# A change to a kernel

A Trainium2 kernel in Tile for eight cores. Each change is traced through the code before it is run; then its result is given, and at the end why.

## The reference

~~~python
import numpy as np
import jax
import jax.numpy as jnp
def _softmax(x, axis=-1):
    return jax.nn.softmax(x, axis=axis)
def _gelu(x):
    return jax.nn.gelu(x, approximate=True)
def _silu(x):
    return jax.nn.silu(x)
def _sigmoid(x):
    return jax.nn.sigmoid(x)
def _layernorm(x, axis=-1, eps=1e-05):
    m = jnp.mean(x, axis=axis, keepdims=True)
    v = jnp.var(x, axis=axis, keepdims=True)
    return (x - m) / jnp.sqrt(v + eps)
def _scatter_add(tgt, idx, src, axis=0):
    return tgt.at[idx].add(src)
def _segment_sum(src, seg, n):
    return jax.ops.segment_sum(src, seg, n)
kernel_name = 'mk_flamingo_gated_d1_seqx_r4_629428'
def setup_float32(seed: int=0):
    np.random.seed(seed)
    _w = jnp.asarray
    def _rec_inputs():
        import jax
        import jax.numpy as jnp
        _rk = jax.random.key(0)
        x = -0.0002928 + 1 * jax.random.normal(jax.random.fold_in(_rk, 1), (32, 256, 256), jnp.float32)
        _lenS = 256 - jax.random.randint(jax.random.fold_in(_rk, 7), (32,), 0, max(1, 256 // 4) + 1, jnp.int32)
        _lenS2 = 77 - jax.random.randint(jax.random.fold_in(_rk, 8), (32,), 0, max(1, 77 // 4) + 1, jnp.int32)
        _ctx_2048P = jax.random.normal(jax.random.fold_in(_rk, 11), (32, 16, 512), jnp.float32)
        _ctx_2048c = jax.random.dirichlet(jax.random.fold_in(_rk, 511), 0.3 * jnp.ones((16,), jnp.float32), (32, 77))
        _ctx_2048t = jnp.einsum('bsk,bkd->bsd', _ctx_2048c, _ctx_2048P)
        _ctx_2048t = _ctx_2048t * jax.lax.rsqrt(jnp.mean(jnp.square(_ctx_2048t)) + 1e-12) * 0.953939
        ctx_2048 = -0.000514642 + 1.00011 * (_ctx_2048t + 0.3 * jax.random.normal(jax.random.fold_in(_rk, 611), (32, 77, 512), jnp.float32))
        _g = jax.random.normal(jax.random.fold_in(_rk, 9001), (2, 1), jnp.float32)
        _g = jnp.sign(_g) * jnp.maximum(jnp.abs(_g), 1.0) + (_g == 0) * 1.0
        g_xattn = _g[0]
        g_ffn = _g[1]
        return (x, ctx_2048, g_xattn, g_ffn)
    x, ctx_2048, g_xattn, g_ffn = _rec_inputs()
    def _L0_xattn_setup():
        import jax, jax.numpy as jnp
        import numpy as np
        NUM_HEADS = 16
        key = jax.random.key(0)
        ks = jax.random.split(key, 5)
        dim = 256
        B, N, N_c = (4, 256, 64)
        x = jax.random.normal(ks[0], (B, N, dim), dtype=jnp.float32)
        context = jax.random.normal(ks[1], (B, N_c, 2 * dim), dtype=jnp.float32)
        w_qkv = jax.random.normal(ks[2], (3 * dim, dim), dtype=jnp.float32) * 0.02
        w_proj = jax.random.normal(ks[3], (dim, dim), dtype=jnp.float32) * 0.02
        b_proj = jax.random.normal(ks[4], (dim,), dtype=jnp.float32) * 0.02
        return {'x': x, 'context': context, 'w_qkv': w_qkv, 'w_proj': w_proj, 'b_proj': b_proj}
    _L0_xattn_all = _L0_xattn_setup()
    _L0_xattn_in = {k: v for k, v in _L0_xattn_all.items() if k in ('w_qkv', 'w_proj', 'b_proj')}
    del _L0_xattn_all
    def _L0_ffn_setup():
        import jax, jax.numpy as jnp
        import numpy as np
        NUM_EXPERTS = 8
        TOP_K = 2
        CAPACITY_FACTOR = 1.25
        key = jax.random.key(0)
        k1, k2, k3, k4, k5 = jax.random.split(key, 5)
        B, S, H, I, E = (4, 512, 256, 1024, NUM_EXPERTS)
        return {'hidden_states': jax.random.normal(k1, (B, S, H), dtype=jnp.float32), 'router_gate': jax.random.normal(k2, (H, E), dtype=jnp.float32) * 0.02, 'gate_w': jax.random.normal(k3, (E, H, I), dtype=jnp.float32) * 0.02, 'up_w': jax.random.normal(k4, (E, H, I), dtype=jnp.float32) * 0.02, 'down_w': jax.random.normal(k5, (E, I, H), dtype=jnp.float32) * 0.02}
    _L0_ffn_all = _L0_ffn_setup()
    _L0_ffn_in = {k: v for k, v in _L0_ffn_all.items() if k in ('router_gate', 'gate_w', 'up_w', 'down_w')}
    del _L0_ffn_all
    return {'x': x, 'ctx_2048': ctx_2048, 'g_xattn': g_xattn, 'g_ffn': g_ffn, 'L0_xattn_w_qkv': _L0_xattn_in['w_qkv'], 'L0_xattn_w_proj': _L0_xattn_in['w_proj'], 'L0_xattn_b_proj': _L0_xattn_in['b_proj'], 'L0_ffn_router_gate': _L0_ffn_in['router_gate'], 'L0_ffn_gate_w': _L0_ffn_in['gate_w'], 'L0_ffn_up_w': _L0_ffn_in['up_w'], 'L0_ffn_down_w': _L0_ffn_in['down_w']}
def reference_float32(x, ctx_2048, g_xattn, g_ffn, L0_xattn_w_qkv, L0_xattn_w_proj, L0_xattn_b_proj, L0_ffn_router_gate, L0_ffn_gate_w, L0_ffn_up_w, L0_ffn_down_w):
    import jax
    import jax.numpy as jnp
    def _L0_xattn_ref(x, context, w_qkv, w_proj, b_proj):
        import jax, jax.numpy as jnp
        import numpy as np
        NUM_HEADS = 16
        B, N, C = x.shape
        H = NUM_HEADS
        D = C // H
        scale = D ** (-0.5)
        qkv = (x @ w_qkv.T).reshape(B, N, 3, H, D).transpose(2, 0, 3, 1, 4)
        q, k, v = (qkv[0], qkv[1], qkv[2])
        N_c = context.shape[1]
        kv = context.reshape(B, N_c, 2, H, D).transpose(2, 0, 3, 1, 4)
        extra_k, extra_v = (kv[0], kv[1])
        k = jnp.concatenate([extra_k, k], axis=2)
        v = jnp.concatenate([extra_v, v], axis=2)
        dtype = q.dtype
        attn = jnp.einsum('bhnd,bhmd->bhnm', q * scale, k).astype(jnp.float32)
        attn = jax.nn.softmax(attn, axis=-1).astype(dtype)
        out = jnp.einsum('bhnm,bhmd->bhnd', attn, v)
        out = out.transpose(0, 2, 1, 3).reshape(B, N, C)
        return out @ w_proj.T + b_proj
    def _L0_ffn_ref(hidden_states, router_gate, gate_w, up_w, down_w):
        import jax, jax.numpy as jnp
        import numpy as np
        NUM_EXPERTS = 8
        TOP_K = 2
        CAPACITY_FACTOR = 1.25
        B, S, H = hidden_states.shape
        E = router_gate.shape[1]
        K = TOP_K
        x = hidden_states.reshape(-1, H)
        T = x.shape[0]
        cap = int(CAPACITY_FACTOR * ((T * K + E - 1) // E))
        probs = jax.nn.softmax(x @ router_gate, axis=-1)
        topw, topi = jax.lax.top_k(probs, K)
        topw = topw / (topw.sum(-1, keepdims=True) + 1e-09)
        gates = jnp.zeros((T, E), x.dtype).at[jnp.arange(T)[:, None], topi].set(topw)
        top_g, tok_idx = jax.lax.top_k(gates.T, cap)
        xe = x[tok_idx]
        h = jax.nn.silu(jnp.einsum('ech,ehi->eci', xe, gate_w)) * jnp.einsum('ech,ehi->eci', xe, up_w)
        ye = jnp.einsum('eci,eih->ech', h, down_w) * top_g[..., None]
        out = jnp.zeros_like(x).at[tok_idx.reshape(-1)].add(ye.reshape(-1, H))
        return out.reshape(B, S, H)
    x = x + jnp.tanh(g_xattn[0]) * _L0_xattn_ref(_layernorm(x, axis=-1), ctx_2048, L0_xattn_w_qkv, L0_xattn_w_proj, L0_xattn_b_proj)
    x = x + jnp.tanh(g_ffn[0]) * _L0_ffn_ref(_layernorm(x, axis=-1), L0_ffn_router_gate, L0_ffn_gate_w, L0_ffn_up_w, L0_ffn_down_w)
    return x
_drawn_inputs = setup_float32
def setup_float32(seed=0):
    import zlib
    import numpy as np
    out = dict(_drawn_inputs(seed))
    spreads = {}
    factors = {'L0_xattn_w_qkv': 8.0,
     'L0_xattn_b_proj': 3.784,
     'L0_ffn_router_gate': 8.693,
     'ctx_2048': 8.0,
     'L0_ffn_gate_w': 2.671}
    for name, (base, spread) in spreads.items():
        noise = np.random.default_rng([zlib.crc32(name.encode()), seed]).standard_normal(out[name].shape)
        drawn = base * np.exp(spread * noise) if base else spread * noise
        out[name] = jnp.asarray(drawn.astype(out[name].dtype))
    for name, factor in factors.items():
        out[name] = (out[name] * factor).astype(out[name].dtype)
    return out
def setup_inputs():
    return {k: jnp.asarray(v).astype(jnp.bfloat16) for k, v in setup_float32(0).items()}
def reference(**inputs):
    out = reference_float32(**{k: v.astype(jnp.float32) for k, v in inputs.items()})
    return jax.tree.map(lambda v: v.astype(jnp.bfloat16), out)
~~~

## The kernel

This version passes the check below. Parts that the changes do not touch are left out, as marked.

~~~python
import concourse.bass as bass
import concourse.tile as tile
from concourse import mybir
BF = mybir.dt.bfloat16
F32 = mybir.dt.float32
I32 = mybir.dt.int32
U32 = mybir.dt.uint32
AF = mybir.ActivationFunctionType
ALU = mybir.AluOpType
AX = mybir.AxisListType
ALL = [list(range(8))]
MESH = ("core_a", "core_b", "hbm")
NB, NQ, NCX, NH = 4, 256, 77, 16
# ... lines 14 to 19 stand in the diff
    nc = tc.nc
    x, ctx = ins["x"], ins["ctx_2048"]
    wqkv, wproj, bproj = ins["L0_xattn_w_qkv"], ins["L0_xattn_w_proj"], ins["L0_xattn_b_proj"]
    rgate, gw, uw, dw = ins["L0_ffn_router_gate"], ins["L0_ffn_gate_w"], ins["L0_ffn_up_w"], ins["L0_ffn_down_w"]
    out = outs[0]
    xd = [nc.dram_tensor(f"xd{h}", [8 * 512, ROW], I32) for h in range(2)]
    y2 = [nc.dram_tensor(f"y2{h}", [1024, 256], BF) for h in range(2)]
    from contextlib import ExitStack
    es = ExitStack()
    cs = es.enter_context(tc.tile_pool(name="cs", bufs=1))
    wk = es.enter_context(tc.tile_pool(name="wk", bufs=2))
    psm = es.enter_context(tc.tile_pool(name="psm", bufs=1, space=bass.MemoryType.PSUM))
    prs = ExitStack()
    ats = ExitStack()
    at = ats.enter_context(tc.tile_pool(name="at", bufs=1))
    aw = ats.enter_context(tc.tile_pool(name="aw", bufs=2))
    pr = prs.enter_context(tc.tile_pool(name="pr", bufs=1, side="right"))
    bigs = [psm.tile([128, 2, 512], F32, name=f"bg{i}") for i in range(2)]
    ones_ = [psm.tile([128, 512], F32, name=f"ms{i}") for i in range(4)]
    kinds = {"big": bigs, "sco": ones_[0:2], "misc": ones_[2:4], "gu": None}
    turn = {k: 0 for k in kinds}
    turn["sg"] = 0
    def take(kind, tiles):
        turn[kind] += 1
        return tiles[turn[kind] % len(tiles)]
    def bigt():
        return take("big", bigs)
    def bank(kind, shape, dt):
        t = take(kind, kinds[kind])[:]
        if dt != F32:
            t = t.bitcast(dt)
        n = 1
        for d in shape[1:]:
            n *= d
        t = t[:, 0:n]
        if len(shape) == 3:
            t = t.rearrange("p (a b) -> p a b", a=shape[1])
        return t
    def misc(shape, dt):
        return bank("misc", shape, dt)
    def sco(shape, dt):
        return bank("sco", shape, dt)
    xb = cs.tile([128, 8, 256], BF, name="xb")
    wqn = pr.tile([128, 6, 256], BF, name="wqn")
    wpn = pr.tile([128, 2, 256], BF, name="wpn")
    cx = pr.tile([128, NB, 512], BF, name="cx")
    gb = cs.tile([1, 2], BF, name="gb")
    bp = cs.tile([1, 256], BF, name="bp")
    rg = cs.tile([128, 2, 8], BF, name="rg")
    nc.sync.dma_start(out=xb[:, 0:2], in_=x[0:1].rearrange("b (q p) c -> p (b q) c", p=128))
    nc.scalar.dma_start(out=gb[:, 0:1], in_=ins["g_xattn"][:].unsqueeze(0))
    nc.scalar.dma_start(out=gb[:, 1:2], in_=ins["g_ffn"][:].unsqueeze(0))
    nc.sync.dma_start(out=wqn[:], in_=wqkv[:, :].rearrange("(m p) c -> p m c", p=128))
    nc.sync.dma_start(out=xb[:, 2:8], in_=x[1:4].rearrange("b (q p) c -> p (b q) c", p=128))
    nc.sync.dma_start(out=cx[0:NCX], in_=ctx[:, :, :].rearrange("b s d -> s b d"))
    nc.scalar.dma_start(out=bp[:], in_=bproj[:].unsqueeze(0))
    nc.sync.dma_start(out=wpn[:], in_=wproj[:, :].rearrange("(m p) c -> p m c", p=128))
    nc.scalar.dma_start(out=rg[:], in_=rgate[:, :].rearrange("(k p) e -> p k e", p=128))
    gt = cs.tile([1, 2], F32, name="gt")
    nc.scalar.activation(gt[:], gb[:], AF.Tanh)
    NE = 6
    def load_expert(pool, e):
        g = pool.tile([128, 2, 1024], BF, name=f"wg{e}")
        u = pool.tile([128, 2, 1024], BF, name=f"wu{e}")
        d = pool.tile([128, 8, 256], BF, name=f"wd{e}")
        nc.sync.dma_start(out=g[:], in_=gw[e].rearrange("(k p) i -> p k i", p=128))
        nc.sync.dma_start(out=u[:], in_=uw[e].rearrange("(k p) i -> p k i", p=128))
        nc.sync.dma_start(out=d[:], in_=dw[e].rearrange("(k p) c -> p k c", p=128))
        return g, u, d
    ident = cs.tile([128, 128], BF, name="ident")
    upper = cs.tile([128, 128], BF, name="upper")
    ones = cs.tile([128, 128], BF, name="ones")
    mhalf = cs.tile([128, 8], F32, name="mhalf")
    onef = cs.tile([1, 128], F32, name="onef")
    wqT = pr.tile([128, 2, 4, 4, 32], BF, name="wqT")
    wkT = pr.tile([128, 2, 4, 4, 32], BF, name="wkT")
    nc.vector.memset(wqT[:], 0.0)
    nc.vector.memset(wkT[:], 0.0)
    nc.vector.memset(onef[:], 1.0)
    nc.gpsimd.memset(ones[:], 1.0)
    nc.gpsimd.affine_select(out=ident[:], in_=ones[:], compare_op=ALU.is_equal, fill=0.0, base=0, pattern=[[-1, 128]], channel_multiplier=1)
    nc.gpsimd.memset(mhalf[:], -0.5)
    cp = pr.tile([128, NB, 16, 32], BF, name="cp")
    nc.gpsimd.memset(cp[:], 0.0)
    for g in range(4):
        nc.gpsimd.memset(cp[:, :, 4 * g:4 * g + 4, 16 + g:17 + g], 1.0)
    V = [at.tile([128, 3, 16, 17], BF, name=f"V{b}") for b in range(NB)]
    for b in range(NB):
        nc.gpsimd.memset(V[b][:, :, :, 16:17], 1.0)
    NMP = 3
    mpad = [at.tile([128, 4, 32], BF, name=f"mpad{i}") for i in range(NMP)]
    for i in range(NMP):
        nc.gpsimd.memset(mpad[i][:], 0.0)
    oc = cs.tile([128, 4, 1], F32, name="oc")
    nc.vector.tensor_reduce(out=oc[:, :, 0], in_=ident[:].rearrange("p (j d) -> p d j", d=32)[:, 16:20], axis=AX.X, op=ALU.add)
    x1 = cs.tile([128, 8, 256], F32, name="x1")
    xnT = pr.tile([128, 2, 1024], BF, name="xnT")
    qT = at.tile([128, 4, 1024], BF, name="qT")
    kT = [at.tile([128, 4, 336], BF, name=f"kT{b}") for b in range(NB)]
    wvT = pr.tile([128, 2, 256], BF, name="wvT")
    wpT = at.tile([128, 2, 256], BF, name="wpT")
    tg = cs.tile([128, 2], F32, name="tg")
    def norm_scales(srcs, pool, name):
        n = len(srcs)
        st = pool.tile([128, n, 6], F32, name="st" + name, bufs=1)
        mv = pool.tile([128, n, 2], F32, name="mv" + name, bufs=1)
        for i, s in enumerate(srcs):
            nc.vector.bn_stats(st[:, i], s)
        for i in range(n):
            nc.vector.bn_aggr(mv[:, i], st[:, i])
        nc.vector.tensor_scalar(mv[:, :, 1:2], mv[:, :, 1:2], 1e-5, None, ALU.add)
        nc.gpsimd.tensor_tensor(mv[:, :, 1], mv[:, :, 1], mhalf[:, 0:n], ALU.pow)
        return mv
    def weights(ms):
        for m in ms:
            pt = misc([128, 2, 128], BF)
            for k in range(2):
                nc.tensor.transpose(pt[:, k], wqn[:, m, k * 128:(k + 1) * 128], ident[:])
            src = pt[:].rearrange("p k (g j d) -> p k g j d", g=2, j=4)
            if m < 2:
                for k in range(2):
                    nc.scalar.mul(wqT[:, k, 2 * m:2 * m + 2, :, 0:16], src[:, k], 0.25)
            elif m < 4:
                for k in range(2):
                    nc.vector.tensor_copy(wkT[:, k, 2 * (m - 2):2 * (m - 2) + 2, :, 0:16], src[:, k])
            else:
                nc.scalar.copy(wvT[:, :, (m - 4) * 128:(m - 3) * 128], pt[:])
    def weights_proj():
        for m in range(2):
            pt = misc([128, 2, 128], BF)
            for k in range(2):
                nc.tensor.transpose(pt[:, k], wpn[:, m, k * 128:(k + 1) * 128], ident[:])
            nc.scalar.copy(wpT[:, :, m * 128:(m + 1) * 128], pt[:])
    def normed(b, mv, i0):
        pt = misc([128, 2, 2, 128], BF) if False else bank("misc", [128, 512], BF).rearrange("p (k q n) -> p k q n", k=2, q=2)
        for qt in range(2):
            t = 2 * b + qt
            xn = aw.tile([128, 256], BF, name="xn")
            nc.vector.tensor_scalar(xn[:], xb[:, t], mv[:, i0 + qt, 0:1], mv[:, i0 + qt, 1:2], ALU.subtract, ALU.mult)
            for k in range(2):
                nc.tensor.transpose(pt[:, k, qt], xn[:, k * 128:(k + 1) * 128], ident[:])
        nc.scalar.copy(xnT[:, :, b * 256:(b + 1) * 256].rearrange("p k (q n) -> p k q n", q=2), pt)
    def prep_ctx(b):
        nc.vector.tensor_copy(cp[0:NCX, b, :, 0:16], cx[0:NCX, b, 0:256].rearrange("p (h d) -> p h d", d=16))
        pt = misc([128, 4, 80], BF)
        for g in range(4):
            nc.tensor.transpose(pt[:, g, 0:NCX], cp[0:NCX, b, 4 * g:4 * g + 4].rearrange("p j d -> p (j d)"), ident[0:NCX, 0:NCX])
        nc.vector.tensor_copy(kT[b][:, :, 256:256 + NCX], pt[:, :, 0:NCX])
        nc.gpsimd.tensor_copy(V[b][0:NCX, 2, :, 0:16], cx[0:NCX, b, 256:512].rearrange("p (h d) -> p h d", d=16))
    def prep_qk(b, w, isk):
        tk = slice(b * 256, (b + 1) * 256)
        p = bigt()
        for g in range(4):
            for k in range(2):
                nc.tensor.matmul(p[:, g // 2, (g % 2) * 256:(g % 2 + 1) * 256], lhsT=w[:, k, g].rearrange("p j d -> p (j d)"), rhs=xnT[:, k, tk], start=k == 0, stop=k == 1)
        pv = p[:].rearrange("p a (g n) -> p (a g) n", g=2)
        if isk:
            nc.vector.tensor_tensor(kT[b][:, :, 0:256], pv, oc[:].to_broadcast([128, 4, 256]), ALU.add)
        else:
            nc.scalar.copy(qT[:, :, tk], pv)
    def prep_v(b):
        p = sco([128, 2, 256], F32)
        for qt in range(2):
            for k in range(2):
                nc.tensor.matmul(p[:, qt], lhsT=xnT[:, k, b * 256 + qt * 128:b * 256 + (qt + 1) * 128], rhs=wvT[:, k], start=k == 0, stop=k == 1)
        nc.scalar.copy(V[b][:, 0:2, :, 0:16], p[:].rearrange("p t (h d) -> p t h d", d=16))
    qas, pss, pcs = {}, {}, {}
    def s1(b, qt, u):
        t = 2 * b + qt
        tok = slice(t * 128, (t + 1) * 128)
        mp = mpad[u % NMP]
        kb = kT[b]
        for jp in range(2):
            ss = [sco([128, 4, NCX], F32) for _ in range(2)]
            for g in range(4):
                for jj in range(2):
                    r = slice(32 * (2 * jp + jj), 32 * (2 * jp + jj) + 32)
# ... lines 197 to 207 stand in the diff
        pc = aw.tile([128, 2, 2, 512], BF, name="pc")
        pss[u], pcs[u] = ps, pc
        for jp in range(2):
            rr = [slice(32 * (2 * jp + jj), 32 * (2 * jp + jj) + 32) for jj in range(2)]
            for gp in range(2):
                s = bigt()
                for gg in range(2):
                    for kt in range(2):
                        for jj in range(2):
                            c = (gg * 2 + kt) * 128
                            nc.tensor.matmul(s[:, jj, c:c + 128], lhsT=kb[rr[jj], 2 * gp + gg, kt * 128:(kt + 1) * 128], rhs=qa[rr[jj], 2 * gp + gg, :], start=True, stop=True)
                nc.scalar.activation(ps[:, jp, gp], s[:], AF.Exp)
                yield
            s = bigt()
            for g in range(4):
                for jj in range(2):
                    nc.tensor.matmul(s[0:NCX, jj, g * 128:(g + 1) * 128], lhsT=kb[rr[jj], g, 256:256 + NCX], rhs=qa[rr[jj], g, :], start=True, stop=True)
            nc.scalar.activation(pc[0:NCX, jp], s[0:NCX], AF.Exp)
            yield
    def s3(b, qt, u):
        t = 2 * b + qt
        vb, ps, pc = V[b], pss[u], pcs[u]
        o = misc([128, 16, 17], F32)
        for g in range(4):
            for j in range(4):
                h = 4 * g + j
                for kt in range(2):
# ... lines 235 to 261 stand in the diff
    prep_ctx(1)
    prep_qk(1, wqT, 0)
# ... lines 264 to 269 stand in the diff
    nc.gpsimd.iota(iota512[:], pattern=[[512, 8]], base=0, channel_multiplier=0, allow_small_or_imprecise_dtypes=True)
    blank = pr.tile([128, 2, ROW], I32, name="blank")
    nc.gpsimd.memset(blank[:], 0)
    nc.gpsimd.memset(blank[:, :, 128:129], OOB)
    rows = [cs.tile([128, 4, 2, ROW], I32, name=f"row{h}") for h in range(2)]
    for h in range(2):
        nc.gpsimd.iota(rows[h][:, :, :, 128], pattern=[[256, 4], [128, 2]], base=0, channel_multiplier=1)
    sgs = [cs.tile([128, 2, CAP], BF, name=f"sg{i}") for i in range(3)]
    for t in sgs:
        nc.gpsimd.memset(t[:], 0.0)
    W = [load_expert(cs, e) for e in range(3)]
    for h in range(2):
        for e in range(8):
            nc.sync.dma_start(out=xd[h][e * 512:e * 512 + 256, :].rearrange("(c p) w -> p c w", p=128), in_=blank[:])
    W += [load_expert(cs, e) for e in range(3, NE)]
    tgp = misc([128, 2], F32)
    nc.tensor.matmul(tgp[:], lhsT=onef[:], rhs=gt[:], start=True, stop=True)
    nc.vector.tensor_copy(tg[:], tgp[:])
    tbp = misc([128, 256], F32)
    nc.tensor.matmul(tbp[:], lhsT=ones[0:1, :], rhs=bp[:], start=True, stop=True)
    tgb = cs.tile([128, 256], F32, name="tgb")
    nc.vector.tensor_scalar(tgb[:], tbp[:], tg[:, 0:1], None, ALU.mult)
# ... lines 292 to 400 stand in the diff
    every = [[ev.tile([128, 8, 256], BF, name=f"every{h}{i}") for i in range(4)] for h in range(2)]
    gup = [(bigs[0][:, 0], bigs[0][:, 1]), (bigs[1][:, 0], bigs[1][:, 1]), (ones_[0][:], ones_[1][:])]
    turn["gu"] = 0
    seen = set()
# ... lines 405 to 412 stand in the diff
        h, e = items[i]
        xr = fw.tile([128, 2, ROW], I32, name="xr", bufs=5)
        ld = nc.sync.dma_start(out=xr[:], in_=xd[h][e * 512:e * 512 + CAP, :].rearrange("(c p) w -> p c w", p=128))
        after(ld, xdone[h])
        xrs[i] = xr
    def turned(i):
        pt = ones_[2][:].bitcast(BF)[:, 0:512].rearrange("p (k n) -> p k n", k=2)
        for c in range(2):
            xrb = xrs[i][:, c, 0:128].bitcast(BF)
            for k in range(2):
                nc.tensor.transpose(pt[:, k, c * 128:(c + 1) * 128], xrb[:, k * 128:(k + 1) * 128], ident[:])
        xT = fw.tile([128, 2, CAP], BF, name="xeT", bufs=3)
        nc.scalar.copy(xT[:], pt)
        xTs[i] = xT
    def gate_up(i, ip):
        h, e = items[i]
        if ip == 0:
            npe, nact = reg[h]
            r = nc.tensor.shape_register((e % 4) * 2), nc.tensor.shape_register((e % 4) * 2 + 1), nc.scalar.shape_register(e % 4)
            nc.tensor.move_shape([r[0], r[1]], [[(1, npe[e])], [(1, npe[8 + e])]])
            nc.scalar.move_shape([r[2]], [[(1, nact[e]), (CAP, 2)]])
            regs[i] = r
            hTs[i] = fw.tile([128, 8, CAP], BF, name="hT")
        r0, r1, ra = regs[i]
        turn["gu"] += 1
        q = turn["gu"] % 3
        first = ("gu", q) not in seen
        seen.add(("gu", q))
        xT, hT = xTs[i], hTs[i]
        for s in range(2):
            p = gup[q][s]
            w = W[e][s]
            for ii in range(2):
                ic = 2 * ip + ii
                for k in range(2):
                    o, xx = p[:, ii * CAP:(ii + 1) * CAP], xT[:, k]
                    if not first:
                        o, xx = o.shape_from_register(r0), xx.shape_from_register(r0)
                    nc.tensor.matmul(o, lhsT=w[:, k, ic * 128:(ic + 1) * 128], rhs=xx, start=k == 0, stop=k == 1)
        sg = take("sg", sgs)
        nc.scalar.activation(sg[:].shape_from_register(ra), gup[q][0].rearrange("p (a n) -> p a n", a=2).shape_from_register(ra), AF.Silu)
        nc.vector.tensor_tensor(hT[:, 2 * ip:2 * ip + 2], sg[:], gup[q][1].rearrange("p (a n) -> p a n", a=2), ALU.mult)
    def down(i):
        h, e = items[i]
        r1, hT = regs[i][1], hTs[i]
        yp = ones_[3][:].rearrange("p (c n) -> p c n", c=2)
        for c in range(2):
            for ic in range(8):
                o, r = yp[:, c], W[e][2][:, ic]
                if c and i:
                    o, r = o.shape_from_register(r1), r.shape_from_register(r1)
                nc.tensor.matmul(o, lhsT=hT[:, ic, c * 128:(c + 1) * 128], rhs=r, start=ic == 0, stop=ic == 7)
        ys = fw.tile([128, 2, 256], BF, name="ys", bufs=3)
        nc.scalar.copy(ys[:], yp)
        for c in range(2):
            scatter(ydone[h], y2[h], xrs[i][:, c, 128:129].bitcast(U32), ys[:, c], bounds_check=1023, oob_is_err=False)
    def combine(h):
        with tc.collective(replica_groups=ALL, shared_outs=[every[h][i][:] for i in range(4)], sems=4) as cc:
            incs = []
            for i in range(4):
                yt = fw.tile([128, 2, 256], BF, name="yt", bufs=4)
                ld = nc.sync.dma_start(out=yt[:], in_=y2[h][i * 256:(i + 1) * 256, :].rearrange("(k p) c -> p k c", p=128))
                after(ld, ydone[h])
                a = fw.tile([128, 256], F32, name="acc")
                fin = fw.tile([128, 256], BF, name="fin", bufs=4)
                nc.vector.scalar_tensor_tensor(out=a[:], in0=yt[:, 0], scalar=wts[h][:, i, 0:1], in1=x1[:, 2 * i + h], op0=ALU.mult, op1=ALU.add)
                nc.vector.scalar_tensor_tensor(out=fin[:], in0=yt[:, 1], scalar=wts[h][:, i, 1:2], in1=a[:], op0=ALU.mult, op1=ALU.add)
                incs.append(cc.remote_dma_broadcast_einops(every[h][i][:], fin[:], remote_sem=cc.sems[i], repeat="R p f -> S p R f"))
            for i in range(4):
                cc.wait_inc(cc.sems[i], incs[i], acquire=[every[h][i][:]])
        for i in range(4):
            nc.sync.dma_start(out=out[:, h * 128:(h + 1) * 128, :].rearrange("(r i) p c -> p r i c", i=4)[:, :, i], in_=every[h][i][:])
    counts(0)
    for i in range(4):
        fetch(i)
    turned(0)
    for i in range(16):
        if i == 8:
            counts(1)
        for ip in range(4):
# ... lines 493 to 503 left out
    es.close()
~~~

## The check

Each version is built for the chip and then run in the instruction-level simulator with its race detector on. The run must end, and the outputs must be finite and agree with the reference within bounds. A version can fail by a data race, a semaphore race, a deadlock, NaN or inf, wrong values, a read of memory that it has not written, or a refusal by the build. The simulator fills memory that was never written with NaN and refuses most reads of bytes that still belong to an earlier tile. Tile gives a tile its slot at its first write; tiles of one tag take their slots in the order in which the code first writes them, while other ready work may be reordered; a deadlock over slots is found when the kernel is built. The race detector takes semaphore waits and drains, with what follows from them, as order. Queue order serves between TensorE's matmuls and transposes, except in the row-tile case below; on another engine it does not order a compute instruction's write after an earlier compute instruction's read, whatever the distance. It also counts as data races, when nothing orders them, two engines on one PSUM bank and 32-partition quadrant, reads included; two matmuls from different row tiles of one tiling mode into one bank and quadrant; and two Pool instructions in which different Q7 cores both read or both write the same 16 partitions, the cores being counted from each operand's start partition. A wait on an engine's compute instruction covers its earlier compute instructions. Most reads of SBUF or PSUM bytes last written under another tensor's name are refused, padding included.

## Change 1, to the kernel above

~~~diff
--- before.py
+++ after.py
@@ -14,6 +14,7 @@
 ROW = 129
 CAP = 256
 OOB = 1 << 20
+CLAMPED = "DVE clamped the counts to 4..CAP when it wrote them"
 def input_shard_spec():
     return {"x": (MESH, None, None), "ctx_2048": (MESH, None, None)}
 def kernel(tc, ins, outs):
@@ -197,11 +198,13 @@
                     nc.tensor.matmul(ss[jj][:, g], lhsT=qT[r, g, tok], rhs=kb[r, g, 256:256 + NCX], start=True, stop=True)
             for jj in range(2):
                 nc.vector.tensor_reduce(out=mp[:, 2 * jp + jj, 16:20], in_=ss[jj], axis=AX.X, op=ALU.max, negate=True)
+            yield
         mt = misc([128, 1, 128], F32)
         nc.tensor.matmul(mt[:, 0], lhsT=mp[:].rearrange("p j d -> p (j d)"), rhs=ident[:], start=True, stop=True)
         qa = aw.tile([128, 4, 128], BF, name="qa", bufs=3)
         nc.vector.tensor_tensor(qa[:], mt.to_broadcast([128, 4, 128]), qT[:, :, tok], ALU.add)
         qas[u] = qa
+        yield
     def s2(b, qt, u):
         kb, qa = kT[b], qas[u]
         ps = aw.tile([128, 2, 2, 2, 512], BF, name="ps")
@@ -235,27 +238,133 @@
                     c = ((g % 2) * 2 + kt) * 128
                     nc.tensor.matmul(o[:, h], lhsT=ps[:, j // 2, g // 2, j % 2, c:c + 128], rhs=vb[:, kt, h], start=kt == 0, stop=False)
                 nc.tensor.matmul(o[:, h], lhsT=pc[0:NCX, j // 2, j % 2, g * 128:(g + 1) * 128], rhs=vb[0:NCX, 2, h], start=False, stop=True)
+            if g == 1:
+                yield
         rc = aw.tile([128, 16, 1], F32, name="rc")
         nc.vector.reciprocal(rc[:], o[:, :, 16:17])
         on = aw.tile([128, 16, 16], BF, name="on")
         nc.vector.tensor_tensor(on[:], o[:, :, 0:16], rc[:].to_broadcast([128, 16, 16]), ALU.mult)
+        yield
         onf = on[:].rearrange("p h d -> p (h d)")
         pt = misc([128, 2, 128], BF)
         for k in range(2):
             nc.tensor.transpose(pt[:, k], onf[:, k * 128:(k + 1) * 128], ident[:])
         oT = aw.tile([128, 2, 128], BF, name="oT")
         nc.vector.tensor_copy(oT[:], pt[:])
+        yield
         pp = misc([128, 256], F32)
         for k in range(2):
             nc.tensor.matmul(pp[:], lhsT=oT[:, k], rhs=wpT[:, k], start=k == 0, stop=k == 1)
         nc.vector.scalar_tensor_tensor(out=x1[:, t], in0=pp[:], scalar=tg[:, 0:1], in1=x1[:, t], op0=ALU.mult, op1=ALU.add)
+        nc.vector.bn_stats(rst[qt][:, b], x1[:, t])
+        nc.vector.bn_aggr(rmv[qt][:, b], rst[qt][:, b])
+        yield
+    rst = [cs.tile([128, 4, 6], F32, name=f"rst{h}") for h in range(2)]
+    rmv = [cs.tile([128, 4, 2], F32, name=f"rmv{h}") for h in range(2)]
+    mall = [cs.tile([128, 4, 2, 8], BF, name=f"mall{h}") for h in range(2)]
+    msum = [cs.tile([128, 4, 8], BF, name=f"msum{h}") for h in range(2)]
+    lgs = [cs.tile([128, 4, 8], F32, name=f"lg{h}") for h in range(2)]
+    mx8 = [cs.tile([128, 4, 8], F32, name=f"mx{h}") for h in range(2)]
+    SYNC = mybir.DependencyInfo(mybir.DependencyClass.Sync, mybir.DependencyReason.DATA)
+    def scatter(done, dst, idx, src, **kw):
+        i = nc.gpsimd.indirect_dma_start(out=dst[:, :], out_offset=bass.IndirectOffsetOnAxis(ap=idx, axis=0), in_=src, in_offset=None, **kw).ins
+        for o in done:
+            tc.declare_no_dep(i, o, reason="distinct rows")
+        done.append(i)
+    def after(inst, done):
+        for o in done:
+            tc.add_manual_dep(inst.ins, o.name, SYNC, reason="scattered rows")
+    xdone = [[], []]
+    ydone = [[], []]
+    def route(h):
+        mv = rmv[h]
+        nc.vector.tensor_scalar(mv[:, :, 1:2], mv[:, :, 1:2], 1e-5, None, ALU.add)
+        nc.gpsimd.tensor_tensor(mv[:, :, 1], mv[:, :, 1], mhalf[:, 0:4], ALU.pow)
+        yield
+        yield
+        for b in range(4):
+            r0 = rows[h][:, b, 0, 0:128].bitcast(BF)
+            nc.vector.tensor_scalar(r0, x1[:, 2 * b + h], mv[:, b, 0:1], mv[:, b, 1:2], ALU.subtract, ALU.mult)
+            nc.gpsimd.tensor_copy(rows[h][:, b, 1, 0:128], rows[h][:, b, 0, 0:128])
+            if b == 1:
+                yield
+        yield
+        pt = misc([128, 2, 512], BF)
+        for b in range(4):
+            r0 = rows[h][:, b, 0, 0:128].bitcast(BF)
+            for k in range(2):
+                nc.tensor.transpose(pt[:, k, b * 128:(b + 1) * 128], r0[:, k * 128:(k + 1) * 128], ident[:])
+        xT = wk.tile([128, 2, 512], BF, name="xT", bufs=1)
+        nc.vector.tensor_copy(xT[:], pt[:])
+        yield
+        lp = misc([128, 4, 8], F32)
+        for b in range(4):
+            for k in range(2):
+                nc.tensor.matmul(lp[:, b], lhsT=xT[:, k, b * 128:(b + 1) * 128], rhs=rg[:, k], start=k == 0, stop=k == 1)
+        lg = lgs[h]
+        yield
+        nc.vector.tensor_copy(lg[:], lp[:])
+        ix = wk.tile([128, 4, 8], U32, name="ix")
+        for b in range(4):
+            nc.vector.max(mx8[h][:, b], lg[:, b])
+        for b in range(4):
+            nc.vector.max_index(ix[:, b], mx8[h][:, b], lg[:, b])
+        ixf = wk.tile([128, 4, 2, 1], F32, name="ixf")
+        nc.vector.tensor_copy(ixf[:, :, :, 0], ix[:, :, 0:2])
+        i8 = iota8[:].rearrange("p (a b e) -> p a b e", a=1, b=1).to_broadcast([128, 4, 2, 8])
+        nc.vector.tensor_tensor(mall[h][:], ixf[:].to_broadcast([128, 4, 2, 8]), i8, ALU.is_equal)
+        nc.vector.tensor_tensor(msum[h][:], mall[h][:, :, 0], mall[h][:, :, 1], ALU.add)
+        yield
+        pos = misc([128, 5, 8], F32)
+        for b in range(5):
+            if b < 4:
+                nc.tensor.matmul(pos[:, b], lhsT=upper[:], rhs=msum[h][:, b], start=True, stop=b == 0)
+            for i in range(b):
+                nc.tensor.matmul(pos[:, b], lhsT=ones[:], rhs=msum[h][:, i], start=b == 4 and i == 0, stop=i == b - 1)
+        yield
+        pb = wk.tile([128, 4, 1, 8], F32, name="pb")
+        i512 = iota512[:].rearrange("p (a e) -> p a e", a=1).to_broadcast([128, 4, 8])
+        nc.vector.tensor_tensor(pb[:, :, 0], pos[:, 0:4], i512, ALU.add)
+        cf = wk.tile([1, 16], F32, name="cf")
+        nc.vector.tensor_scalar(cf[:, 0:8], pos[0:1, 4], 8.0, float(CAP), ALU.max, ALU.min)
+        nc.vector.tensor_scalar(cf[:, 8:16], pos[0:1, 4], 128.0, 252.0, ALU.is_gt, ALU.mult)
+        sl = wk.tile([128, 4, 2, 8], F32, name="sl")
+        nc.vector.tensor_tensor(sl[:], mall[h][:], pb[:].to_broadcast([128, 4, 2, 8]), ALU.mult)
+        of = wk.tile([128, 8], F32, name="of")
+        nc.vector.tensor_reduce(out=of[:].rearrange("p (a b) -> p a b", a=4), in_=sl[:], axis=AX.X, op=ALU.add)
+        oi = wk.tile([128, 8], U32, name="oi")
+        nc.vector.tensor_copy(oi[:], of[:])
+        nc.vector.tensor_scalar(cf[:, 8:16], cf[:, 8:16], 4.0, None, ALU.add)
+        nc.vector.tensor_copy(cnti[h][:, 0:16], cf[:, 0:16])
+        for b in range(4):
+            for k in range(2):
+                scatter(xdone[h], xd[h], oi[:, 2 * b + k:2 * b + k + 1], rows[h][:, b, k])
+        yield
+        gates(h)
+        yield
+    cnti = [cs.tile([1, 16], I32, name=f"cnti{h}") for h in range(2)]
+    wts = [cs.tile([128, 4, 2], F32, name=f"wts{h}") for h in range(2)]
+    def gates(h):
+        d = wk.tile([128, 4, 8], F32, name="d")
+        nc.vector.tensor_tensor(d[:], mx8[h][:], mx8[h][:, :, 0:1].to_broadcast([128, 4, 8]), ALU.subtract)
+        if h:
+            nc.gpsimd.tensor_tensor(d[:].rearrange("p a e -> p (a e)"), ebase[:], d[:].rearrange("p a e -> p (a e)"), ALU.pow)
+        else:
+            nc.scalar.activation(d[:], d[:], AF.Exp)
+        z = wk.tile([128, 4, 1], F32, name="z")
+        nc.vector.tensor_reduce(out=z[:, :, 0], in_=d[:], axis=AX.X, op=ALU.add)
+        nc.vector.tensor_scalar(z[:], z[:], 1e-9, 1.0, ALU.mult, ALU.add)
+        nc.vector.tensor_tensor(z[:], z[:], d[:, :, 1:2], ALU.add)
+        nc.vector.reciprocal(z[:], z[:])
+        nc.vector.tensor_scalar(z[:], z[:], tg[:, 1:2], None, ALU.mult)
+        nc.vector.tensor_tensor(wts[h][:], d[:, :, 0:2], z[:].to_broadcast([128, 4, 2]), ALU.mult)
     mv0 = norm_scales([xb[:, 0], xb[:, 1]], aw, "a")
+    mv1 = norm_scales([xb[:, t] for t in range(2, 8)], aw, "b")
     weights([0, 1, 2, 3])
     normed(0, mv0, 0)
     prep_qk(0, wqT, 0)
     prep_ctx(0)
     prep_qk(0, wkT, 1)
-    mv1 = norm_scales([xb[:, t] for t in range(2, 8)], aw, "b")
     weights([4, 5])
     prep_v(0)
     normed(1, mv1, 0)
@@ -264,6 +373,8 @@
     prep_qk(1, wkT, 1)
     prep_v(1)
     nc.gpsimd.affine_select(out=upper[:], in_=ones[:], compare_op=ALU.is_gt, fill=0.0, base=0, pattern=[[1, 128]], channel_multiplier=-1)
+    ebase = cs.tile([128, 32], F32, name="ebase")
+    nc.gpsimd.memset(ebase[:], 2.718281828459045)
     iota8 = cs.tile([128, 8], F32, name="iota8")
     iota512 = cs.tile([128, 8], F32, name="iota512")
     nc.gpsimd.iota(iota8[:], pattern=[[1, 8]], base=0, channel_multiplier=0, allow_small_or_imprecise_dtypes=True)
@@ -292,109 +403,64 @@
     for t in range(8):
         nc.gpsimd.tensor_tensor(x1[:, t], xb[:, t], tgb[:], ALU.add)
     weights_proj()
-    mall = [cs.tile([128, 4, 2, 8], BF, name=f"mall{h}") for h in range(2)]
-    msum = [cs.tile([128, 4, 8], BF, name=f"msum{h}") for h in range(2)]
-    lgs = [cs.tile([128, 4, 8], F32, name=f"lg{h}") for h in range(2)]
-    mx8 = [cs.tile([128, 4, 8], F32, name=f"mx{h}") for h in range(2)]
-    SYNC = mybir.DependencyInfo(mybir.DependencyClass.Sync, mybir.DependencyReason.DATA)
-    def scatter(done, dst, idx, src, **kw):
-        i = nc.gpsimd.indirect_dma_start(out=dst[:, :], out_offset=bass.IndirectOffsetOnAxis(ap=idx, axis=0), in_=src, in_offset=None, **kw).ins
-        for o in done:
-            tc.declare_no_dep(i, o, reason="distinct rows")
-        done.append(i)
-    def after(inst, done):
-        for o in done:
-            tc.add_manual_dep(inst.ins, o.name, SYNC, reason="scattered rows")
-    xdone = [[], []]
-    ydone = [[], []]
-    def route(h):
-        mv = norm_scales([x1[:, 2 * b + h] for b in range(4)], wk, "r")
-        pt = misc([128, 2, 512], BF)
-        for b in range(4):
-            r0 = rows[h][:, b, 0, 0:128].bitcast(BF)
-            r1 = rows[h][:, b, 1, 0:128].bitcast(BF)
-            nc.vector.tensor_scalar(r0, x1[:, 2 * b + h], mv[:, b, 0:1], mv[:, b, 1:2], ALU.subtract, ALU.mult)
-            nc.vector.tensor_copy(r1, r0)
-            for k in range(2):
-                nc.tensor.transpose(pt[:, k, b * 128:(b + 1) * 128], r0[:, k * 128:(k + 1) * 128], ident[:])
-        xT = wk.tile([128, 2, 512], BF, name="xT", bufs=1)
-        nc.vector.tensor_copy(xT[:], pt[:])
-        lp = misc([128, 4, 8], F32)
-        for b in range(4):
-            for k in range(2):
-                nc.tensor.matmul(lp[:, b], lhsT=xT[:, k, b * 128:(b + 1) * 128], rhs=rg[:, k], start=k == 0, stop=k == 1)
-        lg = lgs[h]
-        nc.vector.tensor_copy(lg[:], lp[:])
-        ix = wk.tile([128, 4, 8], U32, name="ix")
-        for b in range(4):
-            nc.vector.max(mx8[h][:, b], lg[:, b])
-        for b in range(4):
-            nc.vector.max_index(ix[:, b], mx8[h][:, b], lg[:, b])
-        ixf = wk.tile([128, 4, 2, 1], F32, name="ixf")
-        nc.vector.tensor_copy(ixf[:, :, :, 0], ix[:, :, 0:2])
-        i8 = iota8[:].rearrange("p (a b e) -> p a b e", a=1, b=1).to_broadcast([128, 4, 2, 8])
-        nc.vector.tensor_tensor(mall[h][:], ixf[:].to_broadcast([128, 4, 2, 8]), i8, ALU.is_equal)
-        nc.vector.tensor_tensor(msum[h][:], mall[h][:, :, 0], mall[h][:, :, 1], ALU.add)
-        pos = misc([128, 5, 8], F32)
-        for b in range(5):
-            if b < 4:
-                nc.tensor.matmul(pos[:, b], lhsT=upper[:], rhs=msum[h][:, b], start=True, stop=b == 0)
-            for i in range(b):
-                nc.tensor.matmul(pos[:, b], lhsT=ones[:], rhs=msum[h][:, i], start=b == 4 and i == 0, stop=i == b - 1)
-        pb = wk.tile([128, 4, 1, 8], F32, name="pb")
-        i512 = iota512[:].rearrange("p (a e) -> p a e", a=1).to_broadcast([128, 4, 8])
-        nc.vector.tensor_tensor(pb[:, :, 0], pos[:, 0:4], i512, ALU.add)
-        cf = wk.tile([1, 16], F32, name="cf")
-        nc.vector.tensor_scalar(cf[:, 0:8], pos[0:1, 4], 8.0, float(CAP), ALU.max, ALU.min)
-        nc.vector.tensor_scalar(cf[:, 8:16], pos[0:1, 4], 128.0, 252.0, ALU.is_gt, ALU.mult)
-        sl = wk.tile([128, 4, 2, 8], F32, name="sl")
-        nc.vector.tensor_tensor(sl[:], mall[h][:], pb[:].to_broadcast([128, 4, 2, 8]), ALU.mult)
-        of = wk.tile([128, 8], F32, name="of")
-        nc.vector.tensor_reduce(out=of[:].rearrange("p (a b) -> p a b", a=4), in_=sl[:], axis=AX.X, op=ALU.add)
-        oi = wk.tile([128, 8], U32, name="oi")
-        nc.vector.tensor_copy(oi[:], of[:])
-        nc.vector.tensor_scalar(cf[:, 8:16], cf[:, 8:16], 4.0, None, ALU.add)
-        nc.vector.tensor_copy(cnti[h][:, 0:16], cf[:, 0:16])
-        for b in range(4):
-            for k in range(2):
-                scatter(xdone[h], xd[h], oi[:, 2 * b + k:2 * b + k + 1], rows[h][:, b, k])
-    cnti = [cs.tile([1, 16], I32, name=f"cnti{h}") for h in range(2)]
-    wts = [cs.tile([128, 4, 2], F32, name=f"wts{h}") for h in range(2)]
-    def gates(h):
-        d = wk.tile([128, 4, 8], F32, name="d")
-        nc.vector.tensor_tensor(d[:], mx8[h][:], mx8[h][:, :, 0:1].to_broadcast([128, 4, 8]), ALU.subtract)
-        nc.scalar.activation(d[:], d[:], AF.Exp)
-        z = wk.tile([128, 4, 1], F32, name="z")
-        nc.vector.tensor_reduce(out=z[:, :, 0], in_=d[:], axis=AX.X, op=ALU.add)
-        nc.vector.tensor_scalar(z[:], z[:], 1e-9, 1.0, ALU.mult, ALU.add)
-        nc.vector.tensor_tensor(z[:], z[:], d[:, :, 1:2], ALU.add)
-        nc.vector.reciprocal(z[:], z[:])
-        nc.vector.tensor_scalar(z[:], z[:], tg[:, 1:2], None, ALU.mult)
-        nc.vector.tensor_tensor(wts[h][:], d[:, :, 0:2], z[:].to_broadcast([128, 4, 2]), ALU.mult)
+    def prep(b):
+        normed(b, mv1, 2 * (b - 1))
+        yield
+        prep_ctx(b)
+        yield
+        prep_qk(b, wqT, 0)
+        yield
+        prep_qk(b, wkT, 1)
+        yield
+        prep_v(b)
+        yield
+    def step(gen):
+        if gen is not None:
+            next(gen, None)
+    def drain(gen):
+        for _ in gen:
+            pass
+    MANUAL = {mybir.EngineType.PE, mybir.EngineType.Activation, mybir.EngineType.DVE}
     units = [(b, h) for h in range(2) for b in range(NB)]
-    s1(0, 0, 0)
-    for u in range(10):
+    drain(s1(0, 0, 0))
+    last = None
+    mans = ExitStack()
+    mans.enter_context(tc.manual_schedule(engines=MANUAL))
+    extra = None
+    for u in range(8):
+        f = s2(*units[u], u)
+        n1 = s1(*units[u + 1], u + 1) if u < 7 else None
         if u < 2:
-            b = u + 2
-            normed(b, mv1, 2 * (b - 1))
-            prep_ctx(b)
-            prep_qk(b, wqT, 0)
-            prep_qk(b, wkT, 1)
-            prep_v(b)
-        if u + 1 < 8:
-            s1(*units[u + 1], u + 1)
-        if u < 8:
-            for _ in s2(*units[u], u):
-                pass
-        if 1 <= u <= 8:
-            s3(*units[u - 1], u - 1)
+            extra = prep(u + 2)
+        elif u == 5:
+            extra = route(0)
+        step(f)
+        step(n1)
+        step(extra)
+        step(f)
+        step(n1)
+        step(extra)
+        step(f)
+        step(last)
+        step(extra)
+        step(f)
+        step(n1)
+        step(last)
+        step(f)
+        step(last)
+        step(extra)
+        step(f)
+        step(last)
+        step(extra)
+        last = s3(*units[u], u)
         if u == 1:
             prs.close()
             wl = es.enter_context(tc.tile_pool(name="wl", bufs=1, side="right", reuse_waits="tile"))
             W += [load_expert(wl, e) for e in range(NE, 8)]
-        if u == 4 or u == 8:
-            route(u // 4 - 1)
-            gates(u // 4 - 1)
+    drain(extra)
+    drain(last)
+    mans.close()
+    drain(route(1))
     ats.close()
     ev = es.enter_context(tc.tile_pool(name="ev", bufs=1, reuse_waits="tile"))
     fw = es.enter_context(tc.tile_pool(name="fw", bufs=2, reuse_waits="tile"))
@@ -405,8 +471,8 @@
     items = [(h, e) for h in range(2) for e in range(8)]
     reg = {}
     def counts(h):
-        _, npe = nc.values_load_multi_w_load_instructions(cnti[h][0:1, 0:16], engines=[mybir.EngineType.PE], min_val=4, max_val=CAP)
-        _, nact = nc.values_load_multi_w_load_instructions(cnti[h][0:1, 0:8], engines=[mybir.EngineType.Activation], min_val=4, max_val=CAP)
+        _, npe = nc.values_load_multi_w_load_instructions(cnti[h][0:1, 0:16], engines=[mybir.EngineType.PE], min_val=4, max_val=CAP, skip_runtime_bounds_check_because=CLAMPED)
+        _, nact = nc.values_load_multi_w_load_instructions(cnti[h][0:1, 0:8], engines=[mybir.EngineType.Activation], min_val=4, max_val=CAP, skip_runtime_bounds_check_because=CLAMPED)
         reg[h] = npe, nact
     xrs, xTs, hTs, regs = {}, {}, {}, {}
     def fetch(i):
~~~

### Trace

1. Hunks in order.
   - `CLAMPED` is a new string.
   - `s1` gains yields after each `jp` and after `qa`.
   - `s3` gains yields after g==1, after `on`, after `oT`, and at its end. It also gains `bn_stats`/`bn_aggr` into `rst`/`rmv`.
   - `route` becomes a generator with statistics from `rmv`, and the row copy moves to `nc.gpsimd.tensor_copy`. `gates` takes a Pool pow through `ebase` for h=1.
   - `mv1` moves earlier. `ebase` is new, `cs` [128,32] F32.
   - The main loop becomes hand interleaving of `f`, `n1`, `extra` and `last` under `manual_schedule` for PE, Activation and DVE.
   - `counts` skips a runtime bounds check.

2. Names and space. `rst` and `rmv` together add 4*6*4 + 4*2*4 = 128 bytes per h, and `ebase` adds 128, so growth is small. `rst[qt][:, b]` is written by `bn_stats` before `bn_aggr` reads it. `rmv[h]` is written for every b by units (b,h). `route(0)` starts at u=5, when `last` at u=4 has finished s3 of unit 3, so all four entries exist. `ebase` is memset before the loop and is first read in `gates(1)`. `mv1` reads only `xb`, which the opening DMAs load.

3. Step counts per trip. The order is:
   f, n1, extra1 | f, n1, extra2 | f, last, extra3 | f, n1, last | f, last, extra4 | f, last, extra5.
   That gives six f, three n1, four last and five extra. `s2` has 2*(2+1)=6 yields, `s1` has 3, `s3` has 4 and `prep` has 5. Every generator gets through its work in its trip; `route`, with 10 yields, takes two.

4. Order of producers. prep(2) ends in u=0 and prep(3) in u=1. s1 of unit 2 is stepped in u=1 and s1 of unit 3 in u=2, each after the `kT` and `qT` it needs. `prs.close()` at the end of u=1 comes after the last `prep`, the last user of `wqT`, `wkT`, `xnT`, `cx` and `cp` in the loop. No read of a closed pool appears in the printed lines.

5. `aw` slots. `pss[u]` is written through u and read by s3(u) during u+1, while `ps` of u+1 is being written: two slots. s3(u) ends by the sixth group of u+1, before the `ps` of u+2. `qa` has three slots and each is read only in the following trip. `mpad` is indexed u % 3 and consumed within its own s1. No wait here points at a later instruction in program order.

6. PSUM rotation is by hand. `misc` takes `ones_[2:4]`, two banks, chosen by `turn[kind] % len(tiles)`. A value is safe only if fewer than two further `misc` takes come before its last read. `sco` and `big` values are used within one segment: `ss` is reduced before the yield, `s` is exponentiated before the yield, and `prep_qk` and `prep_v` drain at once. They are not held over a yield.

7. `misc` values held over a yield are `o` in s3 (taken in L1, read in L2), `lp` (written in one route step, read in the next) and `pos` (likewise). Is there room between L1 and L2? In the trip, L1 is followed by extra3, f, and the third n1, and only then L2. The third n1 is `mt = misc([128, 1, 128], F32)`, one take. So `o` survives only if extra3 takes none.

8. Extra3 by trip. At u=0 and u=1 it is `prep_qk(b, wqT, 0)`, which uses `bigt`: no take, so `o` is in one bank and `mt` in the other. At u=2 to 4 `extra` is exhausted. At u=5 extra3 is the third route segment (rows for b=0,1): no take.

9. Route segments:
   - S1: add and pow
   - S2: empty
   - S3: b 0,1
   - S4: b 2,3
   - S5: pt and xT
   - S6: lp
   - S7: lg through msum
   - S8: pos
   - S9: pb through scatter
   - S10: gates

   u=5 runs S1 to S5. u=6 keeps the same `extra` and runs S6 to S10, so extra3 at u=6 is S8, with `pos = misc([128, 5, 8], F32)`.

10. u=6 by hand, with L1's take numbered k. L1 (s3 of unit 5) writes `o`, heads 0 to 7, fp32 columns 0 to 135, in bank k%2. S8 takes k+1, the other bank. The third n1 is s1(units[7]), which exists because u<7; `mt` takes k+2, the bank of `o`. Its matmul with `start=True` writes columns 0 to 127. L2 then runs g=2,3 into columns 136 to 271 and reads all of `o`. Heads 0 to 6, and most of head 7, have lost their sums.

11. Does Tile keep the two apart? Both names are views of one static tile, so it sees one tile with ordered overwrites. It orders the PE write, the DVE read into `qa`, and the later PE and DVE accesses as written. No race arises, and no other tile's name is involved. The stale contents are simply read.

12. What is read? `mt` is the transpose of `mp`. `mp` is zero except in `mp[:, 2 * jp + jj, 16:20]`, after `nc.gpsimd.memset(mpad[i][:], 0.0)`. So partitions with d outside 16 to 19, for instance 0 to 15, hold zero in every column 0 to 127. The denominator columns `o[:, :, 16:17]` for heads 0 to 6 are columns 16, 33, up to 118, all inside. `nc.vector.reciprocal(rc[:], o[:, :, 16:17])` there takes 1/0, which is inf. The next line multiplies `o[:, :, 0:16]`, also 0, by inf, which is NaN in `on`. It passes through the transpose and `wpT` into `x1` for unit 5.

13. `pos` at u=6. It has take k+1. `mt` is k+2, and L3's `pt` is k+3, the bank of `pos`, before extra4 (S9) reads it. The transpose writes 512 bytes from column 0, over the 40 columns of `pos`. The slot indices for h=0 are then attention values, so routing is wrong as well, and an index may fall outside `xd`. This comes after L2.

14. `lp` at u=6: extra1 writes and extra2 reads; between them are f and the second n1, which takes `sco`. That one is intact. The undisturbed trips u=0 to 5, and u=7 with `extra` exhausted, keep `o` intact too.

15. Weighing. The collision in step 10 follows from Python call order and manual scheduling, so it holds on every schedule. It is ordered, so a race report is unlikely. Zero denominators give inf, then NaN, before the damaged `pos` is used in S9. Wrong indices or an out-of-bounds scatter rank behind it. The forecast is failure by NaN or inf.

Verdict before the run: it produces NaN or inf (chance of passing: 4 in 100).

### Result

The version produced NaN or inf.

~~~text
concourse.bass_interp.WorkerFailure: Worker process crashed during simulation: 1 (exit code 1), 2 (exit code 1), 3 (exit code 1), 4 (exit code 1), 5 (exit code 1), 6 (exit code 1), 7 (exit code 1), 8 (exit code 1)
Worker 1 raised bass_rust.NonfiniteError: rc_1475 has 12544 nonfinite elements, 38.28125%
(The other workers' errors are in this exception's `raised`, and on stderr.)
~~~

## Trying a fix

Steps 10 and 12 found it; step 13 is the same slip. The 12544 of 32768 elements read from `rc_1475` are 16 broadcast copies of 112 partitions by 7 heads, exactly step 12's zeros. The repair must keep `pos` from being taken while `o` is open.

~~~diff
--- before.py
+++ after.py
@@ -315,5 +315,4 @@
         nc.vector.tensor_tensor(mall[h][:], ixf[:].to_broadcast([128, 4, 2, 8]), i8, ALU.is_equal)
         nc.vector.tensor_tensor(msum[h][:], mall[h][:, :, 0], mall[h][:, :, 1], ALU.add)
-        yield
         pos = misc([128, 5, 8], F32)
         for b in range(5):
~~~

In trip 6 extra2 now copies `lp` and takes `pos`, then L1 takes `o` in the other bank. Extra3 reads `pos` before `mt` reuses its bank, and L2 reads `o` intact. Extra4 runs `gates(0)`, which takes no bank; route(0) still ends within the trip. No space or slot count changes. Left is a second fault hidden by the NaN, such as in the Pool row copy as int32 or the Pool pow, which weighs little. Chance of passing: 88 in 100.

The patched version passed the check.

The run bears out that route's shift by one segment leaves `o` and `pos` whole; the patched version was not run on a chip. It cures both, and gives up the stop between `msum` and `pos`, so unit 5's `o` matmuls now queue behind `pos` and its wait for `msum`. One phrase is too strong: "must keep `pos` from being taken while `o` is open". `o` survives one later take; moving `mt` elsewhere would also spare it.

## Why change 1 failed

The deciding rule comes from the code: `misc` alternates between two banks, so a value held over a yield survives fewer than two later `misc` takes. Before the change `s3` and `route` ran as whole calls without yields, which protected `o` and `pos`.

On a chip the same ordered overwrite destroys the sums of heads 0 to 6 and part of 7, so the output is harmed too (not run).

The trace in hindsight. The forecast was right, and by the real cause. Step 10 decided it, with step 12 giving the zero denominators. The step counts, the ten route segments and the take parities recount correctly.

One false phrase, in step 11: "The stale contents are simply read". The contents are the newer `mt` values. Step 2 also says that `mv1` reads only `xb`; `norm_scales` reads `mhalf` too, which is memset earlier, so nothing follows from the slip. Step 8 places `o` in a bank at u=0 as well, but `last` is `None` in that trip, so no `o` exists before u=1; nothing follows from this either.

The message does not name the unit, which follows from the step order alone. The NaN in `on` and `x1`, and the second fault of step 13, were not reached. No deciding step rested on left-out lines.

To carry over. When a straight-line routine becomes a generator interleaved by hand, list each PSUM value that lives across a yield, then count the takes from its rotating bank pool before its last read, trip by trip, including the trips where an extra generator spans two.
